# A change to a kernel

A Trainium2 kernel in raw Bass. Each change is traced through the code before it is run; then its result is given, and at the end why.

## The inputs

From the reference program:

~~~python
kernel_name = 'mk_cond_resid_d2_seqx_r8_3fe478'
~~~

The reference program's inputs, by name, type and shape:

~~~text
x: float32 [8, 128, 128]
itok_B_0_8: int32 [8]
itok_B_0_2: int32 [8]
L0_cond_W1: float32 [10, 128, 32]
L0_cond_b1: float32 [10, 32]
L0_cond_W2: float32 [10, 32, 128]
L0_cond_b2: float32 [10, 128]
L0_cond_gamma: float32 [10, 128]
L0_cond_beta: float32 [10, 128]
L1_cond_expert_wi: float32 [4, 128, 512]
L1_cond_expert_wo: float32 [4, 512, 128]
L1_cond_share_wi: float32 [3, 128, 512]
L1_cond_share_wo: float32 [3, 512, 128]
L1_cond_gate_vecs: float32 [3, 4]
L1_cond_gate_w1: float32 [512, 128]
L1_cond_gate_w2: float32 [128, 4]
~~~

## The kernel

This version passes the check below.

~~~python
from contextlib import ExitStack
import concourse.bass as bass
from concourse import mybir
def conditional_residual_mlps(
    nc: bass.Bass,
    x: bass.AP,
    language: bass.AP,
    kind: bass.AP,
    W1: bass.AP,
    b1: bass.AP,
    W2: bass.AP,
    b2: bass.AP,
    gamma: bass.AP,
    beta: bass.AP,
    expert_wi: bass.AP,
    expert_wo: bass.AP,
    share_wi: bass.AP,
    share_wo: bass.AP,
    gate_vecs: bass.AP,
    gate_w1: bass.AP,
    gate_w2: bass.AP,
    out: bass.AP,
):
    f32 = mybir.dt.float32
    f32r = mybir.dt.float32r
    i32 = mybir.dt.int32
    ALU = mybir.AluOpType
    ACT = mybir.ActivationFunctionType
    AX = mybir.AxisListType
    B, S, D = x.shape
    L, _, A = W1.shape
    E, _, F = expert_wi.shape
    SH = share_wi.shape[0]
    T = gate_vecs.shape[0]
    G = SH + 1
    P = 128
    HB = P // A
    NH = B // HB
    HT = HB * S
    FC = F // P
    M = SH + E
    EPS = 1e-5
    assert S == P and D == P and HT == 512 and E == T + 1 and NH == 2 and FC == 4
    ALL, PARTS = None, (0, 1)
    SIZES = (2, 3, 4)
    SLOT_OF = [(par, i) for par in range(2) for i in range(len(SIZES))]
    SLOTS = len(SLOT_OF)
    RUNS = ([("shared", 0, m, ALL) for m in range(SH - 1)]
            + [("slot", k) for k in range(SLOTS)]
            + [("shared", 0, SH - 1, ALL)]
            + [("shared", 1, m, part) for part in PARTS for m in range(SH)])
    SETS, RING = SH + SLOTS, 4
    BUFS = SH + RING
    NQ, NK = 2 * len(SIZES), B + 1
    STEPS = {0: {3: 3, 4: 3, 5: -3, 6: 3}, 1: {0: 1, 2: 1, 3: -2, 4: 4, 5: 1, 6: -2, 7: 1}, 2: {0: 4, 4: -4},
             3: {1: -2, 3: 2, 5: -2, 6: 2, 8: -2}, 4: {3: -2, 4: 2, 6: -2}, 5: {4: -2}}
    UNITS = [(r, c) for r in range(len(RUNS)) for c in range(FC)]
    FIRST_SLOT, END_SLOT = SH - 1, SH - 1 + SLOTS
    LAST = len(RUNS) - 1
    GATE_RUN = LAST - SH
    WARM = 8
    NBUF = 3
    AHEAD = NBUF - 1
    PAIR = 2
    PAIRS = B // PAIR
    GATES = [END_SLOT * FC + 6, (GATE_RUN + 1) * FC + 1]
    BY_POOL = (0, 1)
    MIXTURE_AT = [[(4 + i, i % G, 2 + i // G) for i in range(2 * G)],
                  [(4, 0, HB), (5, 0, HB + 1), (6, 1, HB), (7, 1, HB + 1), (9, 2, HB), (10, 2, HB + 1)]]
    E_AT = {(FIRST_SLOT + 3) * FC + 2 + b: [b] for b in range(B)}
    O_AT = {END_SLOT * FC + 2: [0, 1], END_SLOT * FC + 3: [2, 3], END_SLOT * FC + 4: [4]}
    O_AT.update({END_SLOT * FC + b: [b] for b in range(HB + 1, B)})
    SET_ORDER = [0, 1] + list(range(SH, SETS)) + [2]
    HIGH_AT = {2: [(3, 0)], 3: [(3, 1)], 6: [(4, 0)], 7: [(4, 1)], 9: [(5, 0)], 10: [(5, 1)]}
    for n, w in enumerate(SET_ORDER[5:]):
        HIGH_AT.update({(n + 3) * FC: [(w, 0)], (n + 3) * FC + 2: [(w, 1)]})
    RESULTS = {10: 0, 12: 1}
    ctx = ExitStack()
    with ctx:
        def sb(name, shape, dt=f32):
            return ctx.enter_context(nc.sbuf_tensor(name, shape, dt))
        def sem(name):
            return ctx.enter_context(nc.semaphore(name))
        x_in = sb("x_in", [P, B, D])
        lang_p = sb("lang_p", [P, B], i32)
        kind_p = sb("kind_p", [P, B], i32)
        W1s = sb("W1s", [P, B, A])
        W2z = sb("W2z", [P, PAIRS, PAIR, D])
        b1_l = sb("b1_l", [L, A])
        par_l = sb("par_l", [L, 2, D])
        gv = sb("gv", [P, T, E])
        gw1 = sb("gw1", [P, G, D])
        gw2 = sb("gw2", [P, G])
        w_raw = sb("w_raw", [P, 2, BUFS, F])
        ident = sb("ident", [P, P])
        ones = sb("ones", [P, P])
        lang_no = sb("lang_no", [P, 1])
        one = sb("one", [1, 2])
        lang_f = sb("lang_f", [P, B])
        onehot = sb("onehot", [P, B])
        b1_c = sb("b1_c", [PAIR * A, PAIRS])
        cols_c = sb("cols_c", [P, 2, B])
        warm = sb("warm", [P, HT], mybir.dt.bfloat16)
        xT = sb("xT", [P, B * S])
        ha = sb("ha", [P, PAIRS, S])
        xT_beta = sb("xT_beta", [P, B * S])
        z = sb("z", [P, B, D])
        stats = sb("stats", [P, B, 6])
        mv = sb("mv", [P, B, 2])
        eps = sb("eps", [P, 1])
        deviation = sb("deviation", [P, B])
        rstd = sb("rstd", [P, B])
        x1T = sb("x1T", [P, B * S])
        x1hl = sb("x1hl", [P, B, 2, S], f32r)
        xs = sb("xs", [P, B, 2, S], f32r)
        wh = sb("wh", [P, 2, SETS, F], f32r)
        wl = sb("wl", [P, 2, SETS, F], f32r)
        hh = sb("hh", [P, NBUF, HT], f32r)
        hl = sb("hl", [P, NBUF, HT], f32r)
        mix = sb("mix", [P, G, B * S])
        gq = sb("gq", [P, T, E])
        gm = sb("gm", [P, T])
        gs = sb("gs", [P, T])
        kind_f = sb("kind_f", [P, B])
        seq_no = sb("seq_no", [P, NK])
        key = sb("key", [P, B])
        sq = sb("sq", [P, B, B])
        below = sb("below", [P, 2, B])
        split = sb("split", [P, 2])
        reached = sb("reached", [P, 2, NK])
        steps = sb("steps", [P, 2, NQ, NK])
        taken = sb("taken", [P, 2, NQ, NK])
        N_TAB = B + 2 * NQ
        tab = sb("tab", [P, N_TAB])
        tab_i = sb("tab_i", [P, N_TAB], i32)
        of_type = sb("of_type", [P, T, B])
        picked = sb("picked", [P, 2, T, B])
        w_seq = sb("w_seq", [P, 2, B])
        es = sb("es", [P, 2, B, S])
        gprod = sb("gprod", [P, NH, HB, G])
        gmax = sb("gmax", [P, NH, HB])
        ge = sb("ge", [P, NH, HB, G])
        gsum = sb("gsum", [P, NH, HB])
        grec = sb("grec", [P, NH, HB])
        g = sb("g", [P, NH, HB, G])
        prod = sb("prod", [P, G, S])
        prod2 = sb("prod2", [P, G // 2, S])
        prod1 = sb("prod1", [P, PAIR, S])
        comb = sb("comb", [P, B, S])
        o_sb = sb("o_sb", [P, B, D])
        bank = [ctx.enter_context(nc.psum_tensor(f"bank{n}", [P, 512], f32)) for n in range(8)]
        h_ps = bank[0:NBUF]
        b1_ps = bank[1]
        cols_ps = bank[0]
        acc = bank[3:5]
        xt_ps = [bank[5], bank[3]]
        w1_ps = bank[6]
        y_ps = [bank[7], bank[4], bank[5], bank[7]]
        zt_ps = [bank[1:3], [bank[6], bank[5]]]
        gh_ps = bank[6]
        gl_ps = gh_ps[:, P:]
        last_acc = bank[7]
        t_ps = [bank[5], bank[5], bank[0], bank[1]]
        s_lang, s_kind, s_b1in, s_par, s_gv, s_gate = (
            sem(n) for n in ("s_lang", "s_kind", "s_b1in", "s_par", "s_gv", "s_gate"))
        s_x = [sem(f"s_x_half{h}") for h in range(NH)]
        s_w1 = [sem(f"s_w1_half{h}") for h in range(NH)]
        s_w2 = [sem(f"s_w2_half{h}") for h in range(NH)]
        s_wi = [sem(f"s_wi{w}") for w in range(SETS)]
        s_wo = [sem(f"s_wo{w}") for w in range(SETS)]
        s_ident = sem("s_ident")
        s_gb = sem("s_gb")
        s_ones = sem("s_ones")
        s_langno = sem("s_langno")
        s_zero = sem("s_zero")
        s_onehot = sem("s_onehot")
        s_warm = sem("s_warm")
        s_one = sem("s_one")
        s_cols = sem("s_cols")
        s_colsc = sem("s_colsc")
        s_b1c = sem("s_b1c")
        s_b1p = sem("s_b1p")
        s_xt = sem("s_xt")
        s_xtc = [sem(f"s_xtc_half{h}") for h in range(NH)]
        s_eps = sem("s_eps")
        s_dev = sem("s_dev")
        s_h0 = sem("s_h0")
        s_h0a = sem("s_h0a")
        s_hot = sem("s_hot")
        s_y = sem("s_y")
        s_xb = sem("s_xb")
        s_stat = sem("s_stat")
        s_mv = sem("s_mv")
        s_rstd = sem("s_rstd")
        s_z = sem("s_z")
        s_zt = sem("s_zt")
        s_x1 = sem("s_x1")
        s_x1h = sem("s_x1h")
        s_x1l = sem("s_x1l")
        s_wh = [sem(f"s_wh{w}") for w in range(SETS)]
        s_wl = [sem(f"s_wl{w}") for w in range(SETS)]
        s_mm1 = sem("s_mm1")
        s_hh = sem("s_hh")
        s_hl = sem("s_hl")
        s_mm2 = sem("s_mm2")
        s_out = sem("s_out")
        s_gvq = sem("s_gvq")
        s_gve = sem("s_gve")
        s_seqno = sem("s_seqno")
        s_steps = sem("s_steps")
        s_tab = sem("s_tab")
        s_wseq = sem("s_wseq")
        s_xs = sem("s_xs")
        s_back = sem("s_back")
        s_ec_even = sem("s_ec_even")
        s_ec = sem("s_ec")
        s_ga = sem("s_ga")
        s_gp = sem("s_gp")
        s_gl = sem("s_gl")
        s_gd = sem("s_gd")
        s_ge = sem("s_ge")
        s_g = sem("s_g")
        s_comb = sem("s_comb")
        s_ot = sem("s_ot")
        s_o = sem("s_o")
        s_store = sem("s_store")
        s_part = sem("s_part")
        s_dve = sem("s_dve")
        s_pool = sem("s_pool")
        def half(h):
            return slice(h * HB, (h + 1) * HB)
        def cols(h):
            return slice(h * HT, (h + 1) * HT)
        def seq(b):
            return slice(b * S, (b + 1) * S)
        def pair(n):
            return slice(n * PAIR * S, (n + 1) * PAIR * S)
        def on_all(row):
            return row.rearrange("(a b) -> a b", a=1).to_broadcast([P, B])
        def set_of(r):
            return RUNS[r][2] if RUNS[r][0] == "shared" else r - FIRST_SLOT + SH
        def buf(w):
            return w if w < SH else SH + (w - SH) % RING
        def place(k, what):
            return B + SLOTS * what + k
        def size(k):
            return SIZES[SLOT_OF[k][1]]
        def tokens(row, part):
            if part is ALL:
                return row
            n = S // len(PARTS)
            return row.rearrange("p (s t) -> p s t", t=S)[:, :, part * n:(part + 1) * n]
        def packed(row, r):
            run = RUNS[r]
            if run[0] == "shared":
                return row if run[3] is ALL else row[:, 0:HT // len(PARTS)].rearrange("p (s t) -> p s t", s=HB)
            return row[:, 0:size(run[1]) * S].rearrange("p (s t) -> p s t", t=S)
        def acc_of(r):
            if RUNS[r][0] != "shared":
                return packed(acc[r % 2][:, :], r)
            _, h, m, part = RUNS[r]
            return tokens((last_acc if part is not ALL and m == SH - 1 else acc[r % 2])[:, :], part)
        results = list(RESULTS.values()) + list(range(len(RESULTS), PAIRS))
        block = ctx.enter_context(nc.Block())
        def loaded(engine, name, row, tops):
            regs = [engine.alloc_register(f"{name}{n}") for n in range(len(tops))]
            engine.reg_load(regs, row)
            return [engine.snap(reg, min_val=0, max_val=top) for reg, top in zip(regs, tops)]
        def load_starts(engine):
            engine.wait_ge(s_tab, 1)
            return loaded(engine, "start", tab_i[0:1, place(0, 0):place(SLOTS, 0)], [B - size(k) for k in range(SLOTS)])
        def load_adapters(engine, h, js):
            first, last = h * HB + js[0], h * HB + js[-1]
            langs = loaded(engine, f"lang{first}_", lang_p[0:1, first:last + 1], [L - 1] * len(js))
            for j, lang in zip(js, langs):
                engine.dma_start(W1s[:, h * HB + j, :],
                                 W1[bass.ds(lang, 1), :, :].rearrange("l d a -> (l d) a")).then_inc(s_w1[h], 16)
            engine.wait_ge(s_zero, 1)
            for j, lang in zip(js, langs):
                n, i = divmod(h * HB + j, PAIR)
                engine.dma_start(W2z[A * i:A * i + A, n, i, :],
                                 W2[bass.ds(lang, 1), :, :].rearrange("l a d -> (l a) d")).then_inc(s_w2[h], 16)
        def load_wi(engine, w, src):
            if w >= SH + RING:
                engine.wait_ge(s_wl[w - RING], 2)
            engine.dma_start(w_raw[:, 0, buf(w), :], src).then_inc(s_wi[w], 16)
        def load_wo(engine, w, src):
            engine.dma_start(w_raw[:, 1, buf(w), :].rearrange("p (c d) -> p c d", d=D),
                             src.rearrange("(c p) d -> p c d", p=P)).then_inc(s_wo[w], 16)
        @block.sync
        def _(sp):
            sp.dma_start(lang_p[:, :], on_all(language)).then_inc(s_lang, 16)
            sp.dma_start(x_in[:, half(0), :], x[half(0), :, :].rearrange("b s d -> s b d")).then_inc(s_x[0], 16)
            sp.dma_start(kind_p[:, :], on_all(kind)).then_inc(s_kind, 16)
            sp.dma_start(x_in[:, half(1), :], x[half(1), :, :].rearrange("b s d -> s b d")).then_inc(s_x[1], 16)
            def load_slot(k):
                e = experts[k]
                load_wi(sp, SH + k, expert_wi[bass.ds(e, 1), :, :].rearrange("e d f -> (e d) f"))
                load_wo(sp, SH + k, expert_wo[bass.ds(e, 1), :, :].rearrange("e f d -> (e f) d"))
            sp.wait_ge(s_lang, 16)
            load_adapters(sp, 0, (0, 1))
            load_adapters(sp, 1, range(HB))
            load_wi(sp, 1, share_wi[1, :, :])
            load_wo(sp, 1, share_wo[1, :, :])
            sp.wait_ge(s_tab, 1)
            experts = loaded(sp, "expert", tab_i[0:1, place(0, 1):place(SLOTS, 1)], [E - 1] * SLOTS)
            for k in range(RING):
                load_slot(k)
            ranks = loaded(sp, "rank", tab_i[0:1, 0:B], [B - 1] * B)
            def placed(b):
                return xs[:, :, :, :].bitcast(f32)[:, bass.ds(ranks[b], 1), :, :]
            def given(b):
                return x1hl[:, b:b + 1, :, :].bitcast(f32)
            sp.wait_ge(s_x1h, PAIRS // 2)
            sp.wait_ge(s_x1l, PAIRS // 2)
            for b in range(HB):
                sp.dma_start(placed(b), given(b)).then_inc(s_xs, 16)
            for w in range(SH - 1, SH):
                load_wi(sp, w, share_wi[w, :, :])
                load_wo(sp, w, share_wo[w, :, :])
            sp.dma_start(gw1[:, :, :], gate_w1.rearrange("(i p) d -> p i d", p=P)).then_inc(s_gate, 16)
            sp.dma_start(gw2[:, :], gate_w2).then_inc(s_gate, 16)
            for k in range(RING, SLOTS):
                load_slot(k)
            sp.wait_ge(s_x1h, PAIRS)
            sp.wait_ge(s_x1l, PAIRS)
            for b in range(HB, B):
                sp.dma_start(given(b), placed(b)).then_inc(s_back, 16)
            for i, n in enumerate(results):
                b = slice(n * PAIR, (n + 1) * PAIR)
                sp.wait_ge(s_o, i + 1)
                sp.dma_start(out[b, :, :].rearrange("b s d -> s b d"), o_sb[:, b, :]).then_inc(s_store, 16)
            sp.wait_ge(s_store, 16 * PAIRS)
        @block.gpsimd
        def _(pool):
            chain = [0]
            def link(ins):
                chain[0] += 1
                ins.then_inc(s_pool, 1)
                pool.wait_ge(s_pool, chain[0])
            for k in range(P // A):
                nc.gpsimd.iota(lang_no[A * k:A * k + A, :], pattern=[[0, 1]], base=0, channel_multiplier=1,
                               allow_small_or_imprecise_dtypes=True).then_inc(s_langno, 1)
            pool.wait_ge(s_langno, P // A)
            nc.gpsimd.iota(seq_no[:, :], pattern=[[1, NK]], base=0, channel_multiplier=0,
                           allow_small_or_imprecise_dtypes=True).then_inc(s_seqno, 1)
            link(nc.gpsimd.memset(ident[:, :], 0.0))
            nc.gpsimd.affine_select(out=ident[:, :], in_=ident[:, :], compare_op=ALU.not_equal, fill=1.0,
                                    base=0, pattern=[[-1, P]], channel_multiplier=1).then_inc(s_ident, 1)
            pool.dma_start(par_l[:, 0, :], gamma).then_inc(s_gb, 16)
            pool.dma_start(par_l[:, 1, :], beta).then_inc(s_gb, 16)
            pool.wait_ge(s_zero, 1)
            for i in range(PAIR):
                k = A * (PAIR + i)
                pool.dma_start(W2z[k:k + L, :, i, :], b2.rearrange("l (n d) -> l n d", n=1)
                               .to_broadcast([L, PAIRS, D])).then_inc(s_par, 16)
            pool.dma_start(gv[:, :, :].rearrange("p t e -> p (t e)"),
                           gate_vecs.rearrange("(o t) e -> o (t e)", o=1).to_broadcast([P, T * E])).then_inc(s_gv, 16)
            nc.gpsimd.memset(eps[:, :], EPS).then_inc(s_eps, 1)
            link(nc.gpsimd.memset(steps[:, :, :, :], 0.0))
            for q, at in STEPS.items():
                for k, v in at.items():
                    nc.gpsimd.memset(steps[:, :, q, k:k + 1], float(v)).then_inc(s_steps, 1)
            for par in range(2):
                nc.gpsimd.memset(steps[:, par, len(SIZES):, 0:1], 2.0 + par).then_inc(s_steps, 1)
            def add_beta(h):
                pool.wait_ge(s_colsc, 1)
                pool.wait_ge(s_xtc[h], 1)
                for b in range(h * HB, (h + 1) * HB):
                    nc.gpsimd.tensor_scalar(xT_beta[:, seq(b)], xT[:, seq(b)], cols_c[:, 1, b:b + 1], None,
                                            ALU.add).then_inc(s_xb, 1)
            def weights_low(w, ks=(0, 1)):
                for k in ks:
                    pool.wait_ge(s_wh[w], k + 1)
                    nc.gpsimd.tensor_tensor(wl[:, k, w, :], w_raw[:, k, buf(w), :],
                                            wh[:, k, w, :].bitcast(f32), ALU.subtract).then_inc(s_wl[w], 1)
            def sequence_weights():
                pool.wait_ge(s_tab, 1)
                pool.wait_ge(s_gvq, 2)
                link(nc.gpsimd.tensor_tensor(gq[:, :, :], gq[:, :, :], gm[:, :].unsqueeze(2).to_broadcast([P, T, E]),
                                             ALU.mult))
                for par, ts, e in ((0, slice(0, 1), 0), (0, slice(1, 3), 2), (1, slice(0, 2), 1), (1, slice(2, 3), 3)):
                    n = ts.stop - ts.start
                    link(nc.gpsimd.tensor_tensor(picked[:, par, ts, :], of_type[:, ts, :],
                                                 gq[:, ts, e:e + 1].to_broadcast([P, n, B]), ALU.mult))
                link(nc.gpsimd.tensor_tensor(w_seq[:, :, :], picked[:, :, 0, :], picked[:, :, 1, :], ALU.add))
                nc.gpsimd.tensor_tensor(w_seq[:, :, :], w_seq[:, :, :], picked[:, :, 2, :], ALU.add).then_inc(s_wseq, 1)
            add_beta(0)
            weights_low(0, (0,))
            weights_low(0, (1,))
            add_beta(1)
            weights_low(1)
            for w in SET_ORDER[2:6]:
                weights_low(w)
            sequence_weights()
            for w in SET_ORDER[6:]:
                weights_low(w)
            pool.wait_ge(s_g, 1)
            for b in BY_POOL:
                link(nc.gpsimd.tensor_tensor(prod[:, :, :], mix[:, :, seq(b)],
                                             g[:, 0, b, :].unsqueeze(2).to_broadcast([P, G, S]), ALU.mult))
                link(nc.gpsimd.tensor_tensor(prod2[:, :, :], prod[:, 0:2, :], prod[:, 2:4, :], ALU.add))
                link(nc.gpsimd.tensor_tensor(prod1[:, 0, :], prod2[:, 0, :], prod2[:, 1, :], ALU.add))
                nc.gpsimd.tensor_tensor(comb[:, b, :], prod1[:, 0, :], x1T[:, seq(b)], ALU.add).then_inc(s_part, 1)
            pool.wait_ge(s_g, 2)
            n, b, j = PAIRS - 1, slice(B - PAIR, B), slice(HB - PAIR, HB)
            pool.wait_ge(s_out, LAST - 1)
            link(nc.gpsimd.tensor_tensor(prod[:, :, :].rearrange("p (i b) s -> p i b s", i=2),
                                         mix[:, 0:2, pair(n)].rearrange("p i (b s) -> p i b s", s=S),
                                         g[:, 1, j, 0:2].rearrange("p b i -> p i b").unsqueeze(3)
                                         .to_broadcast([P, 2, PAIR, S]), ALU.mult))
            link(nc.gpsimd.tensor_tensor(prod2[:, :, :], prod[:, 0:2, :], prod[:, 2:4, :], ALU.add))
            link(nc.gpsimd.tensor_tensor(prod1[:, :, :], prod2[:, :, :],
                                         x1T[:, pair(n)].rearrange("p (b s) -> p b s", s=S), ALU.add))
            pool.wait_ge(s_out, LAST)
            link(nc.gpsimd.tensor_tensor(prod[:, 0:2, :], mix[:, 2, pair(n)].rearrange("p (b s) -> p b s", s=S),
                                         g[:, 1, j, 2:3].to_broadcast([P, PAIR, S]), ALU.mult))
            nc.gpsimd.tensor_tensor(comb[:, b, :], prod1[:, :, :], prod[:, 0:2, :], ALU.add).then_inc(s_part, 1)
        @block.scalar
        def _(act):
            act.wait_ge(s_one, 1)
            nc.scalar.activation(one[:, 1:2], one[:, 0:1], ACT.Sqrt)
            act.dma_start(b1_l[:, :], b1).then_inc(s_b1in, 16)
            act.wait_ge(s_lang, 16)
            load_adapters(act, 0, (2, 3))
            load_wi(act, 0, share_wi[0, :, :])
            load_wo(act, 0, share_wo[0, :, :])
            def standard_deviation(n):
                act.wait_ge(s_eps, 1)
                act.wait_ge(s_mv, PAIR * (n + 1))
                b = slice(n * PAIR, (n + 1) * PAIR)
                nc.scalar.activation(deviation[:, b], mv[:, b, 1], ACT.Sqrt, bias=eps[:, :]).then_inc(s_dev, 1)
            def adapter_relu(h):
                act.wait_ge(s_h0, h + 1)
                act.wait_ge(s_b1c, 1)
                for n in (2 * h, 2 * h + 1):
                    nc.scalar.activation(ha[0:PAIR * A, n, :], w1_ps[0:PAIR * A, seq(n)], ACT.Relu,
                                         bias=b1_c[:, n:n + 1]).then_inc(s_h0a, 1)
            def x1_high(n):
                act.wait_ge(s_x1, n + 1)
                if n >= PAIRS // 2:
                    for b in range(n * PAIR, (n + 1) * PAIR):
                        ins = nc.scalar.activation(xs[:, bass.ds(ranks[b], 1), 0, :],
                                                   x1T[:, seq(b)].rearrange("p (a s) -> p a s", a=1), ACT.Copy)
                    ins.then_inc(s_x1h, 1)
                    return
                nc.scalar.activation(x1hl[:, n * PAIR:(n + 1) * PAIR, 0, :],
                                     x1T[:, pair(n)].rearrange("p (b s) -> p b s", s=S), ACT.Copy).then_inc(s_x1h, 1)
            def weights_high(w, k):
                act.wait_ge((s_wi, s_wo)[k][w], 16)
                nc.scalar.activation(wh[:, k, w, :], w_raw[:, k, buf(w), :], ACT.Copy).then_inc(s_wh[w], 1)
            def hidden_high(u):
                act.wait_ge(s_mm1, u + 1)
                if u >= NBUF:
                    act.wait_ge(s_mm2, u - NBUF + 1)
                r = UNITS[u][0]
                nc.scalar.activation(packed(hh[:, u % NBUF, :], r), packed(h_ps[u % NBUF][:, :], r),
                                     ACT.Relu).then_inc(s_hh, 1)
            def shared_output(r):
                _, h, m, part = RUNS[r]
                act.wait_ge(s_mm2, (r + 1) * FC)
                dst, src = tokens(mix[:, 1 + m, cols(h)], part), acc_of(r)
                if r == GATE_RUN:
                    dst, src = dst[:, :, 0], src[:, :, 0]
                nc.scalar.activation(dst, src, ACT.Copy).then_inc(s_out, 1)
            def slot_output(r):
                act.wait_ge(s_mm2, (r + 1) * FC)
                k = RUNS[r][1]
                if SLOT_OF[k][1]:
                    act.wait_ge(s_out, r)
                nc.scalar.activation(es[:, SLOT_OF[k][0], bass.ds(starts[k], size(k)), :], acc_of(r),
                                     ACT.Copy).then_inc(s_out, 1)
            def gate_exp(h):
                act.wait_ge(s_gd, h + 1)
                nc.scalar.activation(ge[:, h, :, :], ge[:, h, :, :], ACT.Exp).then_inc(s_ge, 1)
            def result(n):
                act.wait_ge(s_ot, results.index(n) + 1)
                nc.scalar.activation(o_sb[:, n * PAIR:(n + 1) * PAIR, :].rearrange("p b d -> p (b d)"),
                                     t_ps[n][:, 0:PAIR * S], ACT.Copy).then_inc(s_o, 1)
            def gate_vec_exp():
                act.wait_ge(s_gvq, 1)
                nc.scalar.activation(gq[:, :, :], gq[:, :, :], ACT.Exp).then_inc(s_gve, 1)
            adapter_relu(0)
            act.wait_ge(s_xt, 2)
            nc.scalar.activation(xT[:, cols(1)], xt_ps[1][:, :], ACT.Copy).then_inc(s_xtc[1], 1)
            act.wait_ge(s_tab, 1)
            table = loaded(act, "table", tab_i[0:1, HB:place(SLOTS, 0)],
                           [B - 1] * HB + [B - size(k) for k in range(SLOTS)])
            ranks, starts = dict(zip(range(HB, B), table)), table[HB:]
            standard_deviation(0)
            weights_high(0, 0)
            standard_deviation(1)
            adapter_relu(1)
            weights_high(0, 1)
            x1_high(0)
            x1_high(1)
            for u, (r, c) in enumerate(UNITS):
                hidden_high(u)
                if u == 0:
                    standard_deviation(2)
                    standard_deviation(3)
                if u < 2:
                    weights_high(1, u)
                if u in (3, 4):
                    x1_high(u - 1)
                if u == 8:
                    gate_vec_exp()
                for w, k in HIGH_AT.get(u, ()):
                    weights_high(w, k)
                if r and c == (2 if r <= FIRST_SLOT else 1):
                    if RUNS[r - 1][0] == "shared":
                        shared_output(r - 1)
                    else:
                        slot_output(r - 1)
                for h in range(NH):
                    if u == GATES[h] + 3:
                        gate_exp(h)
                if u - AHEAD - GATES[0] in RESULTS:
                    result(RESULTS[u - AHEAD - GATES[0]])
            result(2)
        @block.vector
        def _(dve):
            chain = [0]
            def link(ins):
                chain[0] += 1
                ins.then_inc(s_dve, 1)
                dve.wait_ge(s_dve, chain[0])
            nc.vector.memset(warm[:, :], 0.0).then_inc(s_warm, 1)
            nc.vector.memset(one[:, 0:1], 1.0).then_inc(s_one, 1)
            nc.vector.memset(W2z[:, :, :, :], 0.0).then_inc(s_zero, 1)
            nc.vector.memset(ones[:, :], 1.0).then_inc(s_ones, 1)
            dve.wait_ge(s_lang, 16)
            link(nc.vector.tensor_copy(lang_f[:, :], lang_p[:, :]))
            dve.wait_ge(s_langno, P // A)
            nc.vector.tensor_scalar(onehot[:, :], lang_f[:, :], lang_no[:, :], None, ALU.is_equal).then_inc(s_onehot, 1)
            dve.wait_ge(s_onehot, 1)
            for i in range(PAIR):
                rows = slice(A * (PAIR + i), A * (PAIR + i) + A)
                nc.vector.tensor_copy(ha[rows, :, :], onehot[rows, i:B:PAIR].unsqueeze(2)
                                      .to_broadcast([A, PAIRS, S])).then_inc(s_hot, 1)
            def tt(dst, a, b, op):
                link(nc.vector.tensor_tensor(dst, a, b, op))
            def stt(dst, a, scalar, b, op0, op1):
                link(nc.vector.scalar_tensor_tensor(out=dst, in0=a, scalar=scalar, in1=b, op0=op0, op1=op1))
            def total(dst, src):
                link(nc.vector.tensor_reduce(dst, src, AX.X, ALU.add))
            def one_seq(row):
                return row.rearrange("p (a s) -> p a s", a=1)
            def across(v, n):
                return v.unsqueeze(1).to_broadcast([P, n, v.shape[1]])
            def down(v, n):
                return v.unsqueeze(2).to_broadcast([P, v.shape[1], n])
            def sort_by_type():
                dve.wait_ge(s_kind, 16)
                dve.wait_ge(s_seqno, 1)
                no_b = seq_no[:, 0:B]
                link(nc.vector.tensor_copy(kind_f[:, :], kind_p[:, :]))
                tt(below[:, :, :], across(kind_f[:, :], 2), down(seq_no[:, 1:3], B), ALU.is_lt)
                total(split[:, :], below[:, :, :])
                tt(of_type[:, :, :], across(kind_f[:, :], T), down(seq_no[:, 0:T], B), ALU.is_equal)
                tt(reached[:, :, :], down(split[:, :], NK), across(seq_no[:, :], 2), ALU.is_ge)
                stt(key[:, :], kind_f[:, :], float(B), no_b, ALU.mult, ALU.add)
                tt(sq[:, :, :], across(key[:, :], B), down(key[:, :], B), ALU.is_lt)
                total(tab[:, 0:B], sq[:, :, :])
            def window_tables():
                dve.wait_ge(s_steps, sum(len(at) for at in STEPS.values()) + 2)
                tt(taken[:, :, :, :], steps[:, :, :, :], reached[:, :, :].unsqueeze(2).to_broadcast([P, 2, NQ, NK]),
                   ALU.mult)
                total(tab[:, B:].rearrange("p (w s i) -> p s w i", w=2, s=2),
                      taken[:, :, :, :].rearrange("p s (w i) k -> p s w i k", w=2))
                nc.vector.tensor_copy(tab_i[:, :], tab[:, :]).then_inc(s_tab, 1)
            def gate_vec_shift():
                dve.wait_ge(s_gv, 16)
                link(nc.vector.tensor_scalar(gv[:, :, :], gv[:, :, :], 10.0, None, ALU.mult))
                link(nc.vector.tensor_reduce(gm[:, :], gv[:, :, :], AX.X, ALU.max))
                nc.vector.tensor_tensor(gq[:, :, :], gv[:, :, :], gm[:, :].unsqueeze(2).to_broadcast([P, T, E]),
                                        ALU.subtract).then_inc(s_gvq, 1)
            def gate_vec_sum():
                dve.wait_ge(s_gve, 1)
                link(nc.vector.tensor_reduce(gs[:, :], gq[:, :, :], AX.X, ALU.add))
                nc.vector.reciprocal(gm[:, :], gs[:, :]).then_inc(s_gvq, 1)
            def load_ranks(lo, hi):
                dve.wait_ge(s_tab, 1)
                return dict(zip(range(lo, hi), loaded(dve, f"rank{lo}_", tab_i[0:1, lo:hi], [B - 1] * (hi - lo))))
            def norm_stats(n):
                dve.wait_ge(s_y, n + 1)
                for b in range(n * PAIR, (n + 1) * PAIR):
                    nc.vector.bn_stats(stats[:, b, :], y_ps[n][:, seq(b % PAIR)]).then_inc(s_stat, 1)
                for b in range(n * PAIR, (n + 1) * PAIR):
                    dve.wait_ge(s_stat, b + 1)
                    nc.vector.bn_aggr(mv[:, b, :], stats[:, b, :]).then_inc(s_mv, 1)
            def norm_apply(n):
                dve.wait_ge(s_dev, n + 1)
                both = slice(n * PAIR, (n + 1) * PAIR)
                nc.vector.reciprocal(rstd[:, both], deviation[:, both]).then_inc(s_rstd, 1)
                dve.wait_ge(s_rstd, n + 1)
                for b in range(n * PAIR, (n + 1) * PAIR):
                    dve.wait_ge(s_mv, b + 1)
                    nc.vector.tensor_scalar(z[:, b, :], y_ps[n][:, seq(b % PAIR)], mv[:, b, 0:1], rstd[:, b:b + 1],
                                            ALU.subtract, ALU.mult).then_inc(s_z, 1)
            def x1_transposed(n):
                h, k = divmod(n, 2)
                dve.wait_ge(s_zt, n + 1)
                dve.wait_ge(s_xb, PAIR * (n + 1))
                for i in range(PAIR):
                    b = n * PAIR + i
                    ins = nc.vector.scalar_tensor_tensor(out=x1T[:, seq(b)], in0=zt_ps[h][k][:, seq(i)],
                                                         scalar=cols_c[:, 0, b:b + 1], in1=xT_beta[:, seq(b)],
                                                         op0=ALU.mult, op1=ALU.add)
                ins.then_inc(s_x1, 1)
            def x1_low(n):
                dve.wait_ge(s_x1h, n + 1)
                if n >= PAIRS // 2:
                    for b in range(n * PAIR, (n + 1) * PAIR):
                        place_b = bass.ds(ranks[b], 1)
                        ins = nc.vector.tensor_tensor(xs[:, place_b, 1, :], one_seq(x1T[:, seq(b)]),
                                                      xs[:, place_b, 0, :].bitcast(f32), ALU.subtract)
                    ins.then_inc(s_x1l, 1)
                    return
                b = slice(n * PAIR, (n + 1) * PAIR)
                nc.vector.tensor_tensor(x1hl[:, b, 1, :], x1T[:, pair(n)].rearrange("p (b s) -> p b s", s=S),
                                        x1hl[:, b, 0, :].bitcast(f32), ALU.subtract).then_inc(s_x1l, 1)
            def hidden_low(u):
                dve.wait_ge(s_hh, u + 1)
                r = UNITS[u][0]
                nc.vector.scalar_tensor_tensor(out=packed(hl[:, u % NBUF, :], r),
                                               in0=packed(h_ps[u % NBUF][:, :], r), scalar=0.0,
                                               in1=packed(hh[:, u % NBUF, :].bitcast(f32), r), op0=ALU.max,
                                               op1=ALU.subtract).then_inc(s_hl, 1)
            def even_part(b):
                dve.wait_ge(s_out, FIRST_SLOT + len(SIZES))
                dve.wait_ge(s_wseq, 1)
                nc.vector.tensor_scalar(one_seq(mix[:, 0, seq(b)]), es[:, 0, bass.ds(ranks[b], 1), :],
                                        w_seq[:, 0, b:b + 1], None, ALU.mult).then_inc(s_ec_even, 1)
            def odd_part(b):
                dve.wait_ge(s_out, END_SLOT)
                dve.wait_ge(s_ec_even, b + 1)
                nc.vector.scalar_tensor_tensor(out=one_seq(mix[:, 0, seq(b)]), in0=es[:, 1, bass.ds(ranks[b], 1), :],
                                               scalar=w_seq[:, 1, b:b + 1], in1=one_seq(mix[:, 0, seq(b)]),
                                               op0=ALU.mult, op1=ALU.add).then_inc(s_ec, 1)
            def gate_products(h):
                dve.wait_ge(s_ga, h + 1)
                nc.vector.scalar_tensor_tensor(out=gprod[:, h, :, :],
                                               in0=gh_ps[:, 0:HB].unsqueeze(2).to_broadcast([P, HB, G]), scalar=0.0,
                                               in1=gw2[:, :].unsqueeze(1).to_broadcast([P, HB, G]), op0=ALU.max,
                                               op1=ALU.mult).then_inc(s_gp, 1)
            def gate_shift(h):
                dve.wait_ge(s_gl, h + 1)
                logits = gl_ps[:, 0:HB * G].rearrange("p (b g) -> p b g", g=G)
                link(nc.vector.tensor_reduce(gmax[:, h, :], logits, AX.X, ALU.max))
                nc.vector.tensor_tensor(ge[:, h, :, :], logits, gmax[:, h, :].unsqueeze(2).to_broadcast([P, HB, G]),
                                        ALU.subtract).then_inc(s_gd, 1)
            def gate_weights(h):
                dve.wait_ge(s_ge, h + 1)
                link(nc.vector.tensor_reduce(gsum[:, h, :], ge[:, h, :, :], AX.X, ALU.add))
                link(nc.vector.reciprocal(grec[:, h, :], gsum[:, h, :]))
                nc.vector.tensor_tensor(g[:, h, :, :], ge[:, h, :, :], grec[:, h, :].unsqueeze(2).to_broadcast([P, HB, G]),
                                        ALU.mult).then_inc(s_g, 1)
                dve.wait_ge(s_g, h + 1)
            done = {}
            def mixture_term(i, b):
                if b in done:
                    dve.wait_ge(s_dve, done[b])
                if i == 0:
                    dve.wait_ge(s_ec, b + 1)
                h, j = divmod(b, HB)
                ins = nc.vector.scalar_tensor_tensor(
                    out=comb[:, b, :], in0=mix[:, i, seq(b)] if h == 0 or i < G - 1 else last_acc[:, seq(j)],
                    scalar=g[:, h, j, i:i + 1], in1=comb[:, b, :] if i else x1T[:, seq(b)],
                    op0=ALU.mult, op1=ALU.add)
                if i == G - 1:
                    ins.then_inc(s_comb, 1)
                else:
                    chain[0] += 1
                    ins.then_inc(s_dve, 1)
                    done[b] = chain[0]
            dve.wait_ge(s_xt, 1)
            nc.vector.tensor_copy(xT[:, cols(0)], xt_ps[0][:, :]).then_inc(s_xtc[0], 1)
            dve.wait_ge(s_b1p, 1)
            nc.vector.tensor_copy(b1_c[:, :], b1_ps[0:PAIR * A, 0:PAIRS]).then_inc(s_b1c, 1)
            sort_by_type()
            window_tables()
            dve.wait_ge(s_cols, 1)
            nc.vector.tensor_copy(cols_c[:, :, :].rearrange("p n b -> p (n b)"), cols_ps[:, 0:2 * B]).then_inc(s_colsc, 1)
            norm_stats(0)
            norm_stats(1)
            norm_apply(0)
            norm_apply(1)
            dve.wait_ge(s_colsc, 1)
            x1_transposed(0)
            x1_transposed(1)
            x1_low(0)
            x1_low(1)
            norm_stats(2)
            norm_stats(3)
            for u, (r, c) in enumerate(UNITS):
                hidden_low(u)
                if u in (0, 1):
                    norm_apply(u + 2)
                if u in (2, 3):
                    x1_transposed(u)
                if u == 4:
                    ranks = load_ranks(HB, B)
                if u == 5:
                    x1_low(2)
                    x1_low(3)
                if u == 7:
                    gate_vec_shift()
                if u == 10:
                    gate_vec_sum()
                if u == 14:
                    ranks.update(load_ranks(0, HB))
                for b in E_AT.get(u, ()):
                    even_part(b)
                for b in O_AT.get(u, ()):
                    odd_part(b)
                for h in range(NH):
                    if u == GATES[h] + 2:
                        gate_products(h)
                        gate_shift(h)
                    if u == GATES[h] + 3:
                        gate_weights(h)
                    for at, i, b in MIXTURE_AT[h]:
                        if u == GATES[h] + at:
                            if h and i and b == HB:
                                dve.wait_ge(s_out, LAST - 2 + i)
                            mixture_term(i, b)
            dve.wait_ge(s_mm2, len(UNITS))
            for b in range(HB, B):
                if b == B - PAIR:
                    dve.wait_ge(s_part, len(BY_POOL) + 1)
                mixture_term(G - 1, b)
            dve.wait_ge(s_ot, PAIRS)
            dve.wait_ge(s_o, PAIRS - 1)
            nc.vector.tensor_copy(o_sb[:, B - PAIR:B, :].rearrange("p b d -> p (b d)"),
                                  t_ps[PAIRS - 1][:, 0:PAIR * S]).then_inc(s_o, 1)
        @block.tensor
        def _(pe):
            def transpose_x(h):
                pe.wait_ge(s_x[h], 16)
                for j in range(HB):
                    mm = nc.tensor.transpose(xt_ps[h][:, seq(j)], x_in[:, h * HB + j, :], ident[:, :])
                mm.then_inc(s_xt, 1)
            def adapter_in(h):
                pe.wait_ge(s_xtc[h], 1)
                pe.wait_ge(s_w1[h], 16 * HB)
                if h:
                    pe.wait_ge(s_h0a, PAIR)
                for j in range(HB):
                    n, i = divmod(h * HB + j, PAIR)
                    mm = nc.tensor.matmul(w1_ps[A * i:A * i + A, seq(n)], W1s[:, h * HB + j, :], xT[:, seq(h * HB + j)],
                                          start=True, stop=True, skip_group_check=True)
                mm.then_inc(s_h0, 1)
            def adapter_bias():
                for i in range(PAIR):
                    mm = nc.tensor.matmul(b1_ps[A * i:A * i + A, 0:PAIRS], b1_l[:, :], onehot[0:L, i:B:PAIR],
                                          start=True, stop=True, skip_group_check=True)
                mm.then_inc(s_b1p, 1)
            def residual(n):
                if n == 2:
                    pe.wait_ge(s_xtc[0], 1)
                if n == 3:
                    pe.wait_ge(s_z, PAIR)
                nc.tensor.matmul(y_ps[n][:, pair(0)], ident[:, :], x_in[:, n * PAIR:(n + 1) * PAIR, :], start=True,
                                 stop=False, skip_group_check=True)
            def adapter_out(h):
                pe.wait_ge(s_w2[h], 16 * HB)
                if h == 0:
                    pe.wait_ge(s_par, 16 * PAIR)
                    pe.wait_ge(s_hot, PAIR)
                for n in (2 * h, 2 * h + 1):
                    pe.wait_ge(s_h0a, n + 1)
                    nc.tensor.matmul(y_ps[n][:, pair(0)], ha[:, n, :], W2z[:, n, :, :],
                                     start=False, stop=True, skip_group_check=True).then_inc(s_y, 1)
            def transpose_z(n):
                h, k = divmod(n, 2)
                pe.wait_ge(s_z, PAIR * (n + 1))
                if n == 2:
                    pe.wait_ge(s_h0a, PAIRS)
                for i in range(PAIR):
                    mm = nc.tensor.transpose(zt_ps[h][k][:, seq(i)], z[:, n * PAIR + i, :], ident[:, :])
                mm.then_inc(s_zt, 1)
            def first_product(u):
                r, c = UNITS[u]
                run, w = RUNS[r], set_of(r)
                if c == 0 and r <= END_SLOT:
                    pe.wait_ge(s_wh[w], 1)
                    pe.wait_ge(s_wl[w], 1)
                if run == ("slot", 0) and c == 0:
                    pe.wait_ge(s_xs, 16 * HB)
                    pe.wait_ge(s_x1h, PAIRS)
                    pe.wait_ge(s_x1l, PAIRS)
                if run == ("shared", 1, 0, PARTS[0]) and c == 0:
                    pe.wait_ge(s_back, 16 * HB)
                if u >= NBUF:
                    pe.wait_ge(s_hl, u - NBUF + 1)
                dst, chunk = packed(h_ps[u % NBUF][:, :], r), slice(c * P, (c + 1) * P)
                if run[0] == "slot":
                    high, low = (xs[:, bass.ds(starts[run[1]], size(run[1])), i, :] for i in range(2))
                else:
                    n = S // len(PARTS)
                    part = slice(0, S) if run[3] is ALL else slice(run[3] * n, (run[3] + 1) * n)
                    high, low = (x1hl[:, half(run[1]), i, part] for i in range(2))
                nc.tensor.matmul(dst, wh[:, 0, w, chunk], high, start=True, stop=False)
                nc.tensor.matmul(dst, wl[:, 0, w, chunk], high, start=False, stop=False)
                nc.tensor.matmul(dst, wh[:, 0, w, chunk], low, start=False, stop=True).then_inc(s_mm1, 1)
            def opening_products():
                w = set_of(0)
                pe.wait_ge(s_wh[w], 1)
                pe.wait_ge(s_wl[w], 1)
                for n in range(PAIRS // 2):
                    pe.wait_ge(s_x1h, n + 1)
                    high, low = (x1hl[:, n * PAIR:(n + 1) * PAIR, i, :] for i in range(2))
                    def with_high(u):
                        dst, chunk = h_ps[u][:, pair(n)], slice(u * P, (u + 1) * P)
                        nc.tensor.matmul(dst, wh[:, 0, w, chunk], high, start=True, stop=False, skip_group_check=True)
                        nc.tensor.matmul(dst, wl[:, 0, w, chunk], high, start=False, stop=False, skip_group_check=True)
                    def with_low(u):
                        return nc.tensor.matmul(h_ps[u][:, pair(n)], wh[:, 0, w, u * P:(u + 1) * P], low, start=False,
                                                stop=True, skip_group_check=True)
                    with_high(0)
                    if n == 0:
                        with_high(1)
                        pe.wait_ge(s_x1l, 1)
                        with_low(0)
                        with_low(1)
                    else:
                        pe.wait_ge(s_x1l, 2)
                        with_low(0).then_inc(s_mm1, 1)
                        with_high(1)
                        with_low(1).then_inc(s_mm1, 1)
            def second_product(u):
                r, c = UNITS[u]
                w, dst, chunk = set_of(r), acc_of(r), slice(c * P, (c + 1) * P)
                hi, lo = (packed(v[:, u % NBUF, :], r) for v in (hh, hl))
                if c == 0 and r <= END_SLOT:
                    pe.wait_ge(s_wh[w], 2)
                    pe.wait_ge(s_wl[w], 2)
                pe.wait_ge(s_hh, u + 1)
                if c == 0 and r >= 2:
                    pe.wait_ge(s_out, r - 1)
                nc.tensor.matmul(dst, wh[:, 1, w, chunk], hi, start=(c == 0), stop=False)
                nc.tensor.matmul(dst, wl[:, 1, w, chunk], hi, start=False, stop=False)
                pe.wait_ge(s_hl, u + 1)
                nc.tensor.matmul(dst, wh[:, 1, w, chunk], lo, start=False, stop=(c == FC - 1)).then_inc(s_mm2, 1)
            def gate_hidden(h):
                for i in range(G):
                    mm = nc.tensor.matmul(gh_ps[:, 0:HB], gw1[:, i, :], mix[:, i, cols(h)][:, 0:HT:S],
                                          start=(i == 0), stop=(i == G - 1))
                mm.then_inc(s_ga, 1)
            def gate_logits(h):
                pe.wait_ge(s_gp, h + 1)
                nc.tensor.matmul(gl_ps[:, 0:HB * G], ones[:, :], gprod[:, h, :, :].rearrange("p b g -> p (b g)"),
                                 start=True, stop=True).then_inc(s_gl, 1)
            def transpose_result(n):
                if n < PAIRS // 2 and results.index(n):
                    pe.wait_ge(s_o, results.index(n))
                for i in range(PAIR):
                    b, dst = n * PAIR + i, t_ps[n][:, seq(i)]
                    if b in BY_POOL:
                        pe.wait_ge(s_part, BY_POOL.index(b) + 1)
                    else:
                        pe.wait_ge(s_comb, b + 1 - len(BY_POOL))
                    mm = nc.tensor.transpose(dst, comb[:, b, :], ident[:, :])
                mm.then_inc(s_ot, 1)
            def raise_clock():
                for _ in range(WARM):
                    nc.tensor.matmul(acc[1][:, :], warm[:, 0:P], warm[:, :], start=True, stop=True)
            pe.wait_ge(s_warm, 1)
            raise_clock()
            pe.wait_ge(s_ident, 1)
            transpose_x(0)
            pe.wait_ge(s_onehot, 1)
            pe.wait_ge(s_b1in, 16)
            adapter_bias()
            residual(0)
            residual(1)
            pe.wait_ge(s_gb, 32)
            for n in range(2):
                mm = nc.tensor.matmul(cols_ps[:, n * B:(n + 1) * B], par_l[:, n, :], onehot[0:L, :],
                                      start=True, stop=True)
            mm.then_inc(s_cols, 1)
            adapter_in(0)
            transpose_x(1)
            adapter_out(0)
            residual(2)
            starts = load_starts(pe)
            adapter_in(1)
            transpose_z(0)
            residual(3)
            transpose_z(1)
            adapter_out(1)
            opening_products()
            for u, (r, c) in enumerate(UNITS):
                if u + AHEAD < len(UNITS):
                    first_product(u + AHEAD)
                for h in range(NH):
                    if u == GATES[h] + 1:
                        gate_logits(h)
                second_product(u)
                if u in (1, 2):
                    transpose_z(u + 1)
                for h in range(NH):
                    if u == GATES[h]:
                        pe.wait_ge(s_out, (END_SLOT + 1, GATE_RUN + 1)[h])
                        pe.wait_ge(s_ec, HB * (h + 1))
                        if h == 0:
                            pe.wait_ge(s_gate, 32)
                            pe.wait_ge(s_ones, 1)
                        gate_hidden(h)
                if u - GATES[0] in RESULTS:
                    transpose_result(RESULTS[u - GATES[0]])
            for n in range(PAIRS // 2, PAIRS):
                transpose_result(n)
_INS = ['x', 'itok_B_0_8', 'itok_B_0_2', 'L0_cond_W1', 'L0_cond_b1', 'L0_cond_W2', 'L0_cond_b2', 'L0_cond_gamma',
        'L0_cond_beta', 'L1_cond_expert_wi', 'L1_cond_expert_wo', 'L1_cond_share_wi', 'L1_cond_share_wo',
        'L1_cond_gate_vecs', 'L1_cond_gate_w1', 'L1_cond_gate_w2']
def kernel(**inputs):
    import numpy as _np
    import concourse.bacc as _bacc
    from concourse import mybir as _mybir
    from concourse.bass_utils import run_bass_kernel_spmd as _run
    nc = _bacc.Bacc("TRN2", target_bir_lowering=False, num_devices=1)
    arrays, args = {}, []
    for name in _INS:
        a = _np.ascontiguousarray(inputs[name])
        arrays[f"in_{name}_dram"] = a
        args.append(nc.dram_tensor(f"in_{name}_dram", a.shape, _mybir.dt.from_np(a.dtype), kind="ExternalInput").ap())
    shape = inputs['x'].shape
    args.append(nc.dram_tensor("out_0_dram", shape, _mybir.dt.from_np(_np.dtype('float32')),
                               kind="ExternalOutput").ap())
    conditional_residual_mlps(nc, *args)
    r = _run(nc, [arrays], core_ids=[0])
    return r.results[0]["out_0_dram"]
~~~

## The check

Each version is built for the chip and then run in the instruction-level simulator with its race detector on. The run must end, and the outputs must be finite and agree with the reference within bounds. A version can fail by a data race, a semaphore race, a deadlock, NaN or inf, wrong values, a read of memory that it has not written, or a refusal by the build. The simulator fills memory that was never written with NaN and refuses most reads of bytes that still belong to an earlier tile.

## Change 1, to the kernel above

~~~diff
--- before.py
+++ after.py
@@ -66,7 +66,7 @@
     GATES = [END_SLOT * FC + 6, (GATE_RUN + 1) * FC + 1]
     BY_POOL = (0, 1)
     MIXTURE_AT = [[(4 + i, i % G, 2 + i // G) for i in range(2 * G)],
-                  [(4, 0, HB), (5, 0, HB + 1), (6, 1, HB), (7, 1, HB + 1), (9, 2, HB), (10, 2, HB + 1)]]
+                  [(4, 0, HB), (5, 0, HB + 1), (7, 1, HB), (8, 1, HB + 1), (9, 2, HB), (10, 2, HB + 1)]]
     E_AT = {(FIRST_SLOT + 3) * FC + 2 + b: [b] for b in range(B)}
     O_AT = {END_SLOT * FC + 2: [0, 1], END_SLOT * FC + 3: [2, 3], END_SLOT * FC + 4: [4]}
     O_AT.update({END_SLOT * FC + b: [b] for b in range(HB + 1, B)})
@@ -225,6 +225,7 @@
         s_o = sem("s_o")
         s_store = sem("s_store")
         s_part = sem("s_part")
+        s_early = sem("s_early")
         s_dve = sem("s_dve")
         s_pool = sem("s_pool")
         def half(h):
@@ -410,6 +411,7 @@
                                          g[:, 1, j, 0:2].rearrange("p b i -> p i b").unsqueeze(3)
                                          .to_broadcast([P, 2, PAIR, S]), ALU.mult))
             link(nc.gpsimd.tensor_tensor(prod2[:, :, :], prod[:, 0:2, :], prod[:, 2:4, :], ALU.add))
+            pool.wait_ge(s_early, PAIR)
             link(nc.gpsimd.tensor_tensor(prod1[:, :, :], prod2[:, :, :],
                                          x1T[:, pair(n)].rearrange("p (b s) -> p b s", s=S), ALU.add))
             pool.wait_ge(s_out, LAST)
@@ -657,10 +659,12 @@
                 nc.vector.tensor_tensor(g[:, h, :, :], ge[:, h, :, :], grec[:, h, :].unsqueeze(2).to_broadcast([P, HB, G]),
                                         ALU.mult).then_inc(s_g, 1)
                 dve.wait_ge(s_g, h + 1)
-            done = {}
+            done, early = {}, {}
             def mixture_term(i, b):
                 if b in done:
                     dve.wait_ge(s_dve, done[b])
+                elif b in early:
+                    dve.wait_ge(s_early, early[b])
                 if i == 0:
                     dve.wait_ge(s_ec, b + 1)
                 h, j = divmod(b, HB)
@@ -674,6 +678,16 @@
                     chain[0] += 1
                     ins.then_inc(s_dve, 1)
                     done[b] = chain[0]
+            def last_term(b, part, into):
+                n = S // len(PARTS)
+                ts = slice(part * n, part * n + n)
+                return nc.vector.scalar_tensor_tensor(
+                    out=into[:, ts], in0=last_acc[:, seq(b - HB)][:, ts], scalar=g[:, 1, b - HB, G - 1:G],
+                    in1=into[:, ts], op0=ALU.mult, op1=ALU.add)
+            def early_into_comb(b):
+                dve.wait_ge(s_dve, done.pop(b))
+                last_term(b, 0, comb[:, b, :]).then_inc(s_early, 1)
+                early[b] = PAIR + len(early) + 1
             dve.wait_ge(s_xt, 1)
             nc.vector.tensor_copy(xT[:, cols(0)], xt_ps[0][:, :]).then_inc(s_xtc[0], 1)
             dve.wait_ge(s_b1p, 1)
@@ -720,6 +734,13 @@
                         gate_shift(h)
                     if u == GATES[h] + 3:
                         gate_weights(h)
+                    if h and u == GATES[h] + 3:
+                        dve.wait_ge(s_mm2, (GATE_RUN + 1) * FC)
+                        for b in range(B - PAIR, B):
+                            last_term(b, 0, x1T[:, seq(b)]).then_inc(s_early, 1)
+                    if h and u == GATES[h] + 6:
+                        for b in range(HB, B - PAIR):
+                            early_into_comb(b)
                     for at, i, b in MIXTURE_AT[h]:
                         if u == GATES[h] + at:
                             if h and i and b == HB:
@@ -729,7 +750,9 @@
             for b in range(HB, B):
                 if b == B - PAIR:
                     dve.wait_ge(s_part, len(BY_POOL) + 1)
-                mixture_term(G - 1, b)
+                if b in done:
+                    dve.wait_ge(s_dve, done[b])
+                last_term(b, 1, comb[:, b, :]).then_inc(s_comb, 1)
             dve.wait_ge(s_ot, PAIRS)
             dve.wait_ge(s_o, PAIRS - 1)
             nc.vector.tensor_copy(o_sb[:, B - PAIR:B, :].rearrange("p b d -> p (b d)"),
@@ -839,6 +862,8 @@
                 pe.wait_ge(s_hh, u + 1)
                 if c == 0 and r >= 2:
                     pe.wait_ge(s_out, r - 1)
+                if c == 0 and r == LAST:
+                    pe.wait_ge(s_early, HB)
                 nc.tensor.matmul(dst, wh[:, 1, w, chunk], hi, start=(c == 0), stop=False)
                 nc.tensor.matmul(dst, wl[:, 1, w, chunk], hi, start=False, stop=False)
                 pe.wait_ge(s_hl, u + 1)
~~~

### Trace

1. The hunks, in order.
- MIXTURE_AT[1]: term 1 of sequences 4 and 5 moves from offsets 6, 7 to 7, 8.
- New semaphore `s_early`.
- Pool: `pool.wait_ge(s_early, PAIR)` before the sum that reads x1T of sequences 6, 7.
- Vector: `early` dict and an `elif` wait in `mixture_term`; helpers `last_term` (half of a sequence, reads `last_acc`, bank 7, and `g`) and `early_into_comb`.
- Vector loop: at GATES[1]+3 two half terms go into x1T; at GATES[1]+6 two go into comb.
- Vector tail: the full last term becomes the part 1 half.
- Tensor: `pe.wait_ge(s_early, HB)` before the last run's second product.

2. Constants. HB = 4 and NH = 2 give B = 8, A = 32. The mixture products on `prod[:, 2:4]` and the four-wide tree fit G = 4, SH = 3. RUNS: 0, 1 shared; 2..7 slots; 8 shared; 9, 10, 11 second half, part 0; 12, 13, 14 part 1. LAST = 14, GATE_RUN = 11, 60 units, GATES = [38, 49]. The added blocks stand at u = 52 and u = 55; terms for 4 and 5 are at 53, 54 (i = 0), 56, 57 (i = 1), 58, 59 (i = 2).

3. Is part 0 of bank 7 complete when read at u = 52? Run 11 writes `tokens(last_acc, 0)`, columns 0..63 of each sequence, in units 44..47. The added `dve.wait_ge(s_mm2, (GATE_RUN + 1) * FC)` asks for 48, which is the increment of unit 47. Runs 12 and 13 write `acc[0]` and `acc[1]`, banks 3 and 4; h_ps uses banks 0..2, the gate bank 6, and the early results bank 5. Bank 7 is untouched by the PE until unit 56.

4. Could ScalarE read bank 7 at the same time? The Trainium skill's PSUM page says two engines' reads of one bank and quadrant collide too. ScalarE reads it in `shared_output(11)`, issued at its u = 49, raising s_out to 12. The PE waits for s_out 12 at u = 49 before `gate_hidden(1)`; s_ga, s_gp, s_gl, s_gd and s_ge then lead to `gate_weights(1)` on Vector at u = 52, which stands before the added block. The copy has completed. `shared_output(14)` is never issued, since the loop only emits r-1 with r at most 14. The same chain, ending in `dve.wait_ge(s_g, 2)`, supplies `g[:, 1]`.

5. Does the PE overwrite or collide at unit 56? Its first write to bank 7 stands behind `s_early >= 4`. Vector's increments are 1, 2 (sequences 6, 7 into x1T) and 3, 4 (sequences 4, 5 into comb), each attached to the reading instruction. All four reads are therefore complete. `start=True` clears bits over the bank, not data, and part 0 is no longer read in any case: the tail reads columns 64..127 only, after s_mm2 = 60.

6. Deadlock around that wait? s_early 3 and 4 come after `hidden_low(55)`. That needs s_hh 56, so ScalarE's unit 55, so `first_product(55)`, issued in PE iteration 53, and s_mm2 53. None of these needs unit 56. `first_product(58)`, ahead of the wait in iteration 56, needs s_hl 56, again `hidden_low(55)`. `early_into_comb` waits on s_dve values from u = 53 and 54, and those terms need only s_ec 5 and 6, raised by about u = 37. Vector does not wait for Pool between u = 52 and the tail. At u = 56, s_out 13 is raised by ScalarE at u = 53; at u = 58, s_out 14 is raised by ScalarE at u = 57 after s_mm2 56, which is unit 55. No cycle.

7. The dictionaries. At u = 55, `done.pop(4)` gives the tick of the u = 53 term; `early[4] = 2 + 0 + 1 = 3`. Then `early[5] = 2 + 1 + 1 = 4`. At u = 56 sequence 4 is absent from `done`, so the `elif` waits for 3; at u = 57 sequence 5 waits for 4. Those terms read all 128 columns of comb: 0..63 last written by the half term, 64..127 by term 0, already waited on by the pop. Each then sets `done` anew, so terms 2 at u = 58, 59 take the s_dve branch, and the tail waits on their ticks. With the old offset of 6, term 1 would have met the early block in the same unit; the move keeps term 1 in a later unit than the half term.

8. Who else touches x1T of sequences 6, 7? Writer: `x1_transposed(3)`. Readers: ScalarE `x1_high(3)`, closed by Vector's s_x1h 4 wait in `x1_low(3)`; Vector `x1_low(3)`, whose s_x1l gates the PE from slot 0 on, and so everything by u = 52. No `mixture_term` for 6 or 7 remains in the lists, so the i = 0 branch never rereads x1T there. Pool's first BY_POOL sums use sequences 0 and 1. Pool's read of 6, 7 comes after `s_early >= 2`, both writes complete. Later increments 3 and 4 touch comb 4 and 5 only, and a greater-or-equal wait met late is harmless; one engine alone increments s_early.

9. Arithmetic. Sequences 6, 7: part 0 gets the last term through x1T, then Pool adds terms 0, 1 and 2 over all columns; the tail, after s_part 3, adds part 1. Sequences 4, 5: part 0 once at u = 55, part 1 once in the tail. Each column gets all four terms plus x1T exactly once; only the rounding order differs. The halves are 0..63 and 64..127, matching `tokens`.

10. Counts and legality. s_comb: sequences 2, 3 give 2, the tail gives 3..6, and `transpose_result` asks for b - 1, at most 6. Operands are [P, 64] fp32 with one PSUM tensor input, one SBUF tensor input and a [P, 1] SBUF scalar, output SBUF, all starting at partition 0. In-place use has identical addresses. Semaphores: about 107 named, of the 256 on the core, of which some are reserved.

11. Forecast. No fault is found. The riskiest new access is the early Vector read of bank 7 beside ScalarE's gate copy and the PE's last run; the s_out 12 to s_ge chain closes the first and `pe.wait_ge(s_early, HB)` closes the second. The version should pass.

Verdict before the run: it passes the check (chance of passing: 94 in 100).

### Result

The version passed the check. It also gave the right result on a Trainium2 chip.

## Why change 1 passed

A near version failed with a data race:

~~~text
PsumBankConflict: PSUM bank conflict (core 0): DVE READ(bank7) and the earlier PE WRITE(bank7) both use PSUM bank 7, partitions 0-31, and nothing orders them: the earlier instruction is PE instruction #412 and engine DVE is only synchronized with PE instructions through #403.
Prior Instruction I-2102 :  PE Matmult wait:S[s_hl]>=57 out=[dt.float32@bank7_set+64:[[512, 128], [128, 4], [1, 64]]] in=[dt.float32r@hl_set+1024:[[1536, 128], [1, 256]], dt.float32r@wh_set+5632:[[9216, 128], [1, 128]]] start_tensor_calc=False stop_tensor_calc=False tile_size=(128, 128) tile_position=(0, 0)  update:S[s_mm2]++1
[cut]
~~~

From that version to this one (the hunks that bear on the fault; 2 others are left out):

~~~diff
--- before.py
+++ after.py
@@ -684,8 +686,7 @@
                     in1=into[:, ts], op0=ALU.mult, op1=ALU.add)
             def early_into_comb(b):
-                dve.wait_ge(s_dve, done[b])
-                chain[0] += 1
-                last_term(b, 0, comb[:, b, :]).then_inc(s_dve, 1)
-                done[b] = chain[0]
+                dve.wait_ge(s_dve, done.pop(b))
+                last_term(b, 0, comb[:, b, :]).then_inc(s_early, 1)
+                early[b] = PAIR + len(early) + 1
             dve.wait_ge(s_xt, 1)
             nc.vector.tensor_copy(xT[:, cols(0)], xt_ps[0][:, :]).then_inc(s_xtc[0], 1)
@@ -738,5 +739,5 @@
                         for b in range(B - PAIR, B):
                             last_term(b, 0, x1T[:, seq(b)]).then_inc(s_early, 1)
-                    if h and u == GATES[h] + 8:
+                    if h and u == GATES[h] + 6:
                         for b in range(HB, B - PAIR):
                             early_into_comb(b)
@@ -862,4 +863,6 @@
                 if c == 0 and r >= 2:
                     pe.wait_ge(s_out, r - 1)
+                if c == 0 and r == LAST:
+                    pe.wait_ge(s_early, HB)
                 nc.tensor.matmul(dst, wh[:, 1, w, chunk], hi, start=(c == 0), stop=False)
                 nc.tensor.matmul(dst, wl[:, 1, w, chunk], hi, start=False, stop=False)
~~~

The riskiest new access is Vector's early read of bank 7, columns 0..63 of sequences 4 and 5, shortly before run 14 writes columns 64..127 of the same bank. Disjoint columns do not help. The Trainium skill's PSUM page counts accesses by bank and 32-partition quadrant, and the message does likewise.

`if c == 0 and r == LAST: pe.wait_ge(s_early, HB)` keeps it right. All four early reads carry an `s_early` increment on the reading instruction, so the second product of unit 56, the first write to bank 7 in run 14, starts only after all of them complete.

The near version lacked that wait. Its `early_into_comb` counted on `s_dve` and ran at `GATES[h] + 8`, u = 57. The printed PE write waits for `s_hl` 57, which is `second_product(56)`'s third matmul, and its output starts at bank 7 + 64. The message prints no Vector instruction, so the reader is likely the u = 57 half term. At that point Vector knows of the PE only up to `first_product(57)`. Counting matmuls back from #412 (three for unit 56, three for `first_product(58)`, three for `second_product(55)`) gives #403, as the message says.

In this version the reads stand at u = 55. That placement alone does not order them before the group's first write; the semaphore does.

The trace in hindsight. The forecast was right. Step 5 decided it: four increments, attached to the four readers, against `s_early >= 4` before the PE's next write to bank 7. Step 6 rightly showed that the wait cannot deadlock.

Recounted: GATES = [38, 49], 60 units, `early` values 3 and 4, `s_comb` up to 6, 107 semaphores. Step 2 inferred G and SH from shapes. The message supports this: stride 9216 = 2 × 9 × 512 gives SETS = 9, hence SH = 3.

The result settles the open doubts on the x1T update, the dictionaries and the wait cycle in the simulator. The chip run separately gave right values.

To carry over. When a Vector read of a PSUM bank is moved ahead of a later matmul group into that bank, check that what the PE waits for before the group's first write shows every such read complete, even if the columns are disjoint.
